# Three-bank rotation for the first two doubles' convolutions, a split source for the early shift rows, and a new vector-engine order around the first double

A Trainium2 kernel in raw Bass, reviewed for correctness before it was run.

## The reference

~~~python
import numpy as np
import jax
import jax.numpy as jnp
def _softmax(x, axis=-1):
    return jax.nn.softmax(x, axis=axis)
def _gelu(x):
    return jax.nn.gelu(x, approximate=True)
def _silu(x):
    return jax.nn.silu(x)
def _sigmoid(x):
    return jax.nn.sigmoid(x)
def _layernorm(x, axis=-1, eps=1e-05):
    m = jnp.mean(x, axis=axis, keepdims=True)
    v = jnp.var(x, axis=axis, keepdims=True)
    return (x - m) / jnp.sqrt(v + eps)
def _scatter_add(tgt, idx, src, axis=0):
    return tgt.at[idx].add(src)
def _segment_sum(src, seg, n):
    return jax.ops.segment_sum(src, seg, n)
kernel_name = 'mk_adaln_ffn_d1_seqx_r4_aed725'
def setup_inputs(seed: int=0):
    np.random.seed(seed)
    _w = jnp.asarray
    def _rec_inputs():
        import jax
        import jax.numpy as jnp
        _rk = jax.random.key(seed)
        x = -0.000125 + 0.9999 * jax.random.normal(jax.random.fold_in(_rk, 1), (32, 64, 1024), jnp.float32)
        _lenS = 64 - jax.random.randint(jax.random.fold_in(_rk, 7), (32,), 0, max(1, 64 // 4) + 1, jnp.int32)
        _lenS2 = 64 - jax.random.randint(jax.random.fold_in(_rk, 8), (32,), 0, max(1, 64 // 4) + 1, jnp.int32)
        cond_128 = 0.0061147 + 1.02565 * jax.random.normal(jax.random.fold_in(_rk, 11), (32, 128), jnp.float32)
        fside_S_0 = -0.022604 + 0.987366 * jax.random.normal(jax.random.fold_in(_rk, 12), (64,), jnp.float32)
        return (x, cond_128, fside_S_0)
    x, cond_128, fside_S_0 = _rec_inputs()
    def _L0_cond_setup():
        import jax, jax.numpy as jnp
        import numpy as np
        from jax import lax
        N, C_IN, L = (32, 64, 1024)
        C_OUT, K, GROUPS = (64, 9, 4)
        C_DIM, PAD, STRIDE = (128, 4, 1)
        key = jax.random.key(seed)
        k1, k2, k3, k4, k5 = jax.random.split(key, 5)
        x = jax.random.normal(k1, (N, C_IN, L), dtype=jnp.float32)
        c = jax.random.normal(k2, (N, C_DIM), dtype=jnp.float32)
        weight = jax.random.normal(k3, (C_OUT, C_IN // GROUPS, K), dtype=jnp.float32)
        c_weight = jax.random.normal(k4, (C_OUT, C_DIM), dtype=jnp.float32)
        bias = jax.random.normal(k5, (C_OUT,), dtype=jnp.float32)
        return {'x': x, 'c': c, 'weight': weight, 'c_weight': c_weight, 'bias': bias}
    _L0_cond_all = _L0_cond_setup()
    _L0_cond_in = {k: v for k, v in _L0_cond_all.items() if k in ('weight', 'c_weight')}
    del _L0_cond_all
    def _L0_ffn_setup():
        import jax, jax.numpy as jnp
        import numpy as np
        import math
        IN_DIM = 1024
        FEATURES = 1024
        BATCH, SEQ = (8, 512)
        key = jax.random.key(seed)
        kx, kk = jax.random.split(key)
        x = jax.random.normal(kx, (BATCH, SEQ, IN_DIM), dtype=jnp.float32)
        kernel = jax.random.randint(kk, (IN_DIM, FEATURES), 0, 2) > 0
        scale = jnp.asarray(1.0 / math.sqrt(IN_DIM), dtype=jnp.float32)
        return {'x': x, 'kernel': kernel, 'scale': scale}
    _L0_ffn_all = _L0_ffn_setup()
    _L0_ffn_in = {k: v for k, v in _L0_ffn_all.items() if k in ('kernel', 'scale')}
    del _L0_ffn_all
    return {'x': x, 'cond_128': cond_128, 'fside_S_0': fside_S_0, 'L0_cond_weight': _L0_cond_in['weight'], 'L0_cond_c_weight': _L0_cond_in['c_weight'], 'L0_ffn_kernel': _L0_ffn_in['kernel'], 'L0_ffn_scale': _L0_ffn_in['scale']}
def reference(x, cond_128, fside_S_0, L0_cond_weight, L0_cond_c_weight, L0_ffn_kernel, L0_ffn_scale):
    import jax
    import jax.numpy as jnp
    def _L0_cond_ref(x, c, weight, c_weight, bias):
        import jax, jax.numpy as jnp
        import numpy as np
        from jax import lax
        N, C_IN, L = (32, 64, 1024)
        C_OUT, K, GROUPS = (64, 9, 4)
        C_DIM, PAD, STRIDE = (128, 4, 1)
        out = lax.conv_general_dilated(x, weight, window_strides=(STRIDE,), padding=[(PAD, PAD)], dimension_numbers=('NCH', 'OIH', 'NCH'), feature_group_count=GROUPS)
        ctx = jnp.einsum('nd,od->no', c, c_weight)
        out = out + ctx[:, :, None] + bias[None, :, None]
        return out
    def _L0_ffn_ref(x, kernel, scale):
        import jax, jax.numpy as jnp
        import numpy as np
        import math
        IN_DIM = 1024
        FEATURES = 1024
        BATCH, SEQ = (8, 512)
        w = kernel.astype(x.dtype) * 2.0 - 1.0
        return scale * jnp.einsum('bsi,if->bsf', x, w)
    x = x + _L0_ffn_ref(_L0_cond_ref(x, cond_128, L0_cond_weight, L0_cond_c_weight, fside_S_0), L0_ffn_kernel, L0_ffn_scale)
    return x
_drawn_inputs = setup_inputs
def setup_inputs(seed=0):
    import zlib
    import numpy as np
    out = dict(_drawn_inputs(seed))
    spreads = {}
    factors = {}
    for name, (base, spread) in spreads.items():
        noise = np.random.default_rng([zlib.crc32(name.encode()), seed]).standard_normal(out[name].shape)
        drawn = base * np.exp(spread * noise) if base else spread * noise
        out[name] = jnp.asarray(drawn.astype(out[name].dtype))
    for name, factor in factors.items():
        out[name] = (out[name] * factor).astype(out[name].dtype)
    return out
~~~

## The kernel before

This version passed the check below.

~~~python
import concourse.bass as bass
from concourse import mybir
from contextlib import ExitStack
F32 = mybir.dt.float32
F32R = mybir.dt.float32r
ALU = mybir.AluOpType
ACT = mybir.ActivationFunctionType
P = 128
N, C, L = 32, 64, 1024
TAPS, PAD, GROUPS = 9, 4, 4
CG = C // GROUPS
B = P // CG
M = L // B
K = M // 2
PITCH = 136
BLK_PITCH = 136
PAIRS = N * C // P
DOUBLES = PAIRS // 2
SLOTS = 12
NG = 2 * GROUPS
KH = B // 2
D = 128
BANK = 512
FH = L // BANK
PIECE = BANK // 2
WARM = 14, 2
T = 2 * B
FIRST_BLOCKS = {("ACT", 0): (2, 3), ("SP", 0): (0, 1), ("POOL", 1): (4, 5), ("SP", 1): (6,), ("ACT", 1): (7,)}
FIRST_ORDER = (2, 0, 3, 1), (4, 6, 5, 7)
EARLY = 8
Q_SPLIT = 5
PLAIN = (("A12", "B21", "A"), ("A12", "B22", "B"), ("A22", "B21", "C"), ("A22", "B22", "E"), ("A11", "B11", "A"),
         ("A11", "B12", "B"), ("A21", "B11", "C"), ("A21", "B12", "E"))
CONV_AFTER = {4: 0, 6: 1}
PLAIN_SUMS = {"A": (0, 0), "B": (0, 1), "C": (1, 0), "E": (1, 1)}
PLAIN_BANK = {"P2": "B", "P1": "A", "P5": "C"}
PLAIN_DONE = {"A": 5, "B": 6, "C": 7, "E": 8}
OPERANDS = "A11", "A12", "S1", "S2", "S3", "S4", "A22"
SPLITS = {"A": ("A11", "A12"), "S12": ("S1", "S2"), "S34": ("S3", "S4"), "A22": ("A22",)}
SPLIT_OF = {k: of for of, ks in SPLITS.items() for k in ks}
PRODUCTS = "P1", "P2", "P3", "P4", "P5", "P6", "P7"
OPERAND_OF = {"P1": "A11", "P2": "A12", "P3": "S4", "P4": "A22", "P5": "S1", "P6": "S2", "P7": "S3"}
PRODUCT_OF = {operand: name for name, operand in OPERAND_OF.items()}
SIGNS_OF = {"P1": "B11", "P2": "B21", "P3": "B22", "P4": "T4", "P5": "T1", "P6": "T2", "P7": "T3"}
SUMS = {"C11_P2": (0, 0, "B"), "C11_P1": (0, 0, "A"), "C12_A": (0, 1, "A"), "C22_C": (1, 1, "C"),
        "C22_A": (1, 1, "A"), "C12_C": (0, 1, "C"), "C21_A": (1, 0, "A")}
PRODUCT_READ = {"C11_P2": "P2", "C11_P1": "P1", "C12_A": "P6", "C22_C": "P5", "C22_A": "P7", "C12_C": "P3",
                "C21_A": "P4"}
def conv_product_kernel(nc, x, cond, bias, weight, c_weight, w_bool, scale, shift_dram, out):
    x_pairs = x.rearrange("(j a) c l -> j (a c) l", a=2)
    out_pairs = out.rearrange("(j a) c l -> j (a c) l", a=2)
    ctx = ExitStack()
    with ctx:
        def sb(name, shape, dt=F32):
            return ctx.enter_context(nc.sbuf_tensor(name, shape, dt))
        def ps(name, shape):
            return ctx.enter_context(nc.psum_tensor(name, shape, F32))
        def sem(name):
            return ctx.enter_context(nc.semaphore(name))
        x_phase = [sb(f"x_phase{s}", [P, B, PITCH]) for s in range(2)]
        x_blk = [sb(f"x_blk{s}", [P, NG, BLK_PITCH]) for s in range(2)]
        y_two = [sb(f"y_two{r}", [P, 2, B, C]) for r in range(2)]
        y_sum = [sb(f"y_sum{r}", [P, 2, B, C]) for r in range(2)]
        sums = sb("sums", [P, 4, KH, 2, C])
        s_sum = {k: sums[:, n] for n, k in enumerate(("S1", "S2", "S3", "S4"))}
        hi_all = sb("hi", [P, len(OPERANDS), KH, P], F32R)
        lo_all = sb("lo", [P, len(OPERANDS), KH, P], F32R)
        hi = {k: hi_all[:, n] for n, k in enumerate(OPERANDS)}
        lo = {k: lo_all[:, n] for n, k in enumerate(OPERANDS)}
        hi["A21"], lo["A21"] = hi["S4"], lo["S4"]
        x_nat = sb("x_nat", [P, SLOTS, PAD + L + PAD])
        ident = sb("ident", [C, C])
        w_bytes = sb("w_bytes", [P, B, L], mybir.dt.uint8)
        signs = {k: sb(f"sign_{k}", [P, KH, BANK], F32R) for k in ("B11", "B21", "B22", "T1", "T2", "T3", "T4")}
        signs["B12"] = signs["T4"]
        set_0 = sb("set_0", [P, 3 * K * NG])
        set_1 = w_bytes[:, :, :].rearrange("p u f -> p (u f)").bitcast(F32)[:, 0:3 * K * NG]
        dif = [of[:, 0:2 * K * NG].rearrange("p (e b k) -> p e b k", e=2, b=NG) for of in (set_0[:, :], set_1)]
        odd = [of[:, 2 * K * NG:3 * K * NG].rearrange("p (b k) -> p b k", b=NG) for of in (set_0[:, :], set_1)]
        taps_nat = sb("taps_nat", [C, CG, TAPS])
        taps_exp = sums[0:C].rearrange("o k u a c -> o (k u a c)").rearrange("o (t c q) -> o t c q", t=T, c=CG)
        toeplitz = sb("toeplitz", [P, 3, GROUPS, B, CG])
        warm = sb("warm", [P, BANK], mybir.dt.bfloat16)
        cond_nat = sb("cond_nat", [N, D])
        cw_nat = sb("cw_nat", [C, D])
        cond_t = sb("cond_t", [D, N])
        cw_t = sb("cw_t", [D, C])
        bias_rows = sb("bias_rows", [N, C])
        ones = sb("ones", [N, P])
        early_rows = sb("early_rows", [N, EARLY, C])
        act_warm = sb("act_warm", [C, 1])
        shift_rows = sb("shift_rows", [N, C])
        shift_0 = sb("shift_0", [P, EARLY, C])
        shift = sb("shift", [P, PAIRS, C])
        scale_col = sb("scale_col", [P, 1])
        scale2_col = sb("scale2_col", [P, 1])
        ps_conv = ps("ps_conv", [P, 3, GROUPS, B, CG])
        bank = {k: ps(f"ps_{k}", [P, BANK])[:, :] for k in ("A", "B", "C")}
        ps_toep = ps("ps_toep", [P, 2, B, C])
        ps_last = ps_toep.rearrange("r s u o -> r s (u o)")
        bank["E"] = ps_last[:, 0]
        ps_small = ps_conv[:, 2].rearrange("d g u o -> d (g u o)")
        ps_cond = ps_small[:, 0:N]
        ps_cw = ps_small[:, N:N + C]
        ps_ctx = bank["B"][0:N, 0:C]
        ps_early = bank["C"][:, 0:EARLY * C]
        taps_in, small_in, bias_in, scale_in, shift_in, warm_ok = map(
            sem, ("taps_in", "small_in", "bias_in", "scale_in", "shift_in", "warm_ok"))
        table_ok, ones_ok, rows_ok = sem("table_ok"), sem("ones_ok"), sem("rows_ok")
        w_in = [sem(f"w_in{half}") for half in range(2)]
        x_first = [sem(f"x_first{j}") for j in range(4)]
        x_in = [sem(f"x_in{s}") for s in range(2)]
        blk_first = [[sem(f"blk_first{r}_{a}") for a in range(NG)] for r in range(2)]
        blk_in = [[sem(f"blk_in{s}_{h}") for h in range(2)] for s in range(2)]
        blk_early = sem("blk_early")
        y_in = [sem(f"y_in{s}") for s in range(2)]
        ident_zero, ident_ok, taps_zero, pads_ok, scale_ok, early_done, early_ok = map(
            sem, ("ident_zero", "ident_ok", "taps_zero", "pads_ok", "scale_ok", "early_done", "early_ok"))
        exp_ok, toep_done, toep_ok, small_done, small_ok, ctx_done, shift_ok, shift_out = map(
            sem, ("exp_ok", "toep_done", "toep_ok", "small_done", "small_ok", "ctx_done", "shift_ok", "shift_out"))
        both_ok = sem("both_ok")
        sign_ok = {k: sem(f"sign_ok_{k}") for k in signs}
        conv_done = [sem(f"conv_done{r}") for r in range(2)]
        y_ok = sem("y_ok")
        hi_0 = {k: sem(f"hi_0_{k}") for k in ("A11", "A12", "A21", "A22")}
        lo_0 = {k: sem(f"lo_0_{k}") for k in hi_0}
        plain_done, plain_summed = sem("plain_done"), {k: sem(f"plain_summed_{k}") for k in PLAIN_SUMS}
        phase_ok = [sem(f"phase_ok{r}") for r in range(2)]
        dif_ok = [sem(f"dif_ok{r}") for r in range(2)]
        odd_ok = [sem(f"odd_ok{r}") for r in range(2)]
        m_done = [sem(f"m{n + 1}_done") for n in range(3)]
        mid_ok, y_even_ok, y_odd_ok = map(sem, ("mid_ok", "y_even_ok", "y_odd_ok"))
        s_ok = {k: sem(f"ok_{k}") for k in s_sum}
        hi_ok = {k: sem(f"hi_ok_{k}") for k in SPLITS}
        lo_ok = {k: sem(f"lo_ok_{k}") for k in SPLITS}
        done = {k: sem(f"done_{k}") for k in PRODUCTS}
        summed = {k: sem(f"summed_{k}") for k in SUMS}
        tail_done, tail_ok = sem("tail_done"), sem("tail_ok")
        stored = [sem(f"stored{j}") for j in range(PAIRS)]
        block = ctx.enter_context(nc.Block())
        def runs(d, ahead):
            return d + ahead // 2 < DOUBLES
        def last(d):
            return d == DOUBLES - 1
        def order(d, r):
            return 2 * (d - 2) + r
        def line(d, r, lo_, hi_):
            return x_nat[:, (2 * d + r) % SLOTS, lo_:hi_]
        def row(ap, d, r):
            return ap[2 * d + r]
        def columns(f):
            return PAD + f * BANK, PAD + (f + 1) * BANK
        def wait_blocks(eng, d, r, h):
            if d == 0:
                for a in FIRST_ORDER[h]:
                    eng.wait_ge(blk_first[r][a], 16)
            elif (d, r, h) == (1, 0, 1):
                eng.wait_ge(blk_early, 16 * GROUPS)
            else:
                eng.wait_ge(blk_in[r][h], 16 * GROUPS * (d - 1 if (r, h) == (0, 1) else d))
        def to_block(eng, r, a, landed):
            i, g = a // GROUPS, a % GROUPS
            eng.dma_start(x_blk[r][:, 2 * g + i, 0:M + 1], x_phase[r][a * CG:(a + 1) * CG, :, 0:M + 1]
                          ).then_inc(landed, 16)
        def first_blocks(eng, of, r):
            eng.wait_ge(phase_ok[r], B)
            for h in range(2):
                for a in FIRST_BLOCKS.get((of, h), ()):
                    to_block(eng, r, a, blk_first[r][a])
        def first_phases(copy, q):
            return copy(x_phase[0][:, q, 0:M + 1], x_nat[:, 0, :].rearrange("r (m q) -> r q m", q=B)[:, q])
        def expand_taps(copy, lo_, hi_):
            flat_taps = sums[0:C].rearrange("o k u a c -> o (k u a c)")
            start = flat_taps[:, B - 1 + lo_ * (P - 1):]
            skewed = bass.AP(start.tensor, start.offset, [start.ap[0], [P - 1, hi_ - lo_], [P, TAPS], [B, CG]])
            return copy(skewed, taps_nat[:, :, :].rearrange("o c k -> o k c").unsqueeze(1)
                        .to_broadcast([C, hi_ - lo_, TAPS, CG]))
        def toeplitz_of(copy, s):
            return copy(toeplitz[:, s].rearrange("r g u o -> r u g o"),
                        ps_toep[:, s].rearrange("r u (g o) -> r u g o", g=GROUPS))
        def signs_in(eng, half):
            rows = slice(half * KH, (half + 1) * KH)
            eng.dma_start(w_bytes[:, rows, :], w_bool.rearrange("(m p) f -> m p f", p=B)[:, rows, :]).then_inc(w_in[half], 16)
        def operand(k):
            if k in s_sum:
                return s_sum[k]
            half = slice(0, KH) if k in ("A11", "A21") else slice(KH, B)
            return y_sum[int(k[1]) - 1][:, :, half, :].rearrange("m i u c -> m u i c")
        def group(k):
            if k == "A":
                return y_sum[0][:, :, :, :].rearrange("m i u c -> m u i c")
            if k in ("S12", "S34"):
                n = 0 if k == "S12" else 2
                return sums[:, n:n + 2].rearrange("m n u i c -> m (n u i c)")
            return operand(k)
        def parts(of, k):
            n = OPERANDS.index(SPLITS[k][0])
            both = of[:, n:n + len(SPLITS[k])]
            if k in ("S12", "S34"):
                return both.rearrange("m n u c -> m (n u c)")
            return both.rearrange("m n u (i c) -> m (n u) i c", i=2)
        def images(ap):
            return ap.rearrange("m u (i c) -> m u i c", i=2)
        @block.sync
        def _(sp):
            def load(d, r, landed):
                if 2 * d + r >= SLOTS:
                    sp.wait_ge(stored[2 * d + r - SLOTS], 16)
                sp.dma_start(line(d, r, PAD, PAD + L), row(x_pairs, d, r)).then_inc(landed, 16)
            def to_blocks(d, r):
                if d < 3:
                    sp.wait_ge(conv_done[r], 2 * d)
                else:
                    sp.wait_ge(dif_ok[r], 2 * (d - 2))
                    sp.wait_ge(odd_ok[r], d - 2)
                sp.wait_ge(phase_ok[r], B * (d + 1))
                for a in range(NG):
                    to_block(sp, r, a, blk_in[r][a // GROUPS])
            def store(d, r):
                if d == 0:
                    for k, (of, f) in PLAIN_SUMS.items():
                        if of == r:
                            sp.wait_ge(plain_summed[k], 1)
                else:
                    for k, (of, f, b) in SUMS.items():
                        if of == r and not (last(d) and k == "C21_A"):
                            sp.wait_ge(summed[k], d)
                sp.dma_start(row(out_pairs, d, r), line(d, r, PAD, PAD + L)).then_inc(stored[2 * d + r], 16)
            def store_last(d):
                for k in ("C22_C", "C22_A"):
                    sp.wait_ge(summed[k], d)
                sp.dma_start(out_pairs[2 * d + 1][:, BANK:L], line(d, 1, *columns(1))).then_inc(stored[2 * d + 1], 16)
                for piece in range(2):
                    sp.wait_ge(tail_ok, piece + 2)
                    c = piece * PIECE
                    sp.dma_start(out_pairs[2 * d + 1][:, c:c + PIECE], line(d, 1, PAD + c, PAD + c + PIECE)
                                 ).then_inc(stored[2 * d + 1], 16)
            def step(d):
                if runs(d, 4):
                    to_blocks(d + 2, 0)
                    load(d + 3, 0, x_in[0]) if runs(d, 6) else None
                    to_blocks(d + 2, 1)
                    load(d + 3, 1, x_in[1]) if runs(d, 6) else None
                store(d, 0)
                if last(d):
                    store_last(d)
                else:
                    store(d, 1)
            load(0, 0, x_first[0])
            load(0, 1, x_first[1])
            signs_in(sp, 0)
            first_blocks(sp, "SP", 0)
            first_blocks(sp, "SP", 1)
            load(1, 0, x_first[2])
            signs_in(sp, 1)
            load(1, 1, x_first[3])
            sp.wait_ge(conv_done[0], 2)
            sp.wait_ge(phase_ok[0], 2 * B)
            for a in range(GROUPS):
                to_block(sp, 0, a, blk_in[0][0])
            load(2, 0, x_in[0])
            to_blocks(1, 1)
            load(2, 1, x_in[1])
            for d in range(DOUBLES):
                step(d)
            for j in range(PAIRS - 1):
                sp.wait_ge(stored[j], 16)
            sp.wait_ge(stored[PAIRS - 1], 16 * 3)
        @block.gpsimd
        def _(pool):
            pool.dma_start(bias_rows[:, :], bias.to_broadcast([N, C])).then_inc(bias_in, 16)
            nc.gpsimd.memset(ident[:, :], 0.0).then_inc(ident_zero, 1)
            pool.wait_ge(ident_zero, 1)
            nc.gpsimd.affine_select(out=ident[:, :], in_=ident[:, :], compare_op=ALU.not_equal, fill=1.0,
                                    base=0, pattern=[[-1, C]], channel_multiplier=1).then_inc(ident_ok, 1)
            nc.gpsimd.memset(ones[:, :], 1.0).then_inc(ones_ok, 1)
            nc.gpsimd.memset(x_nat[:, :, 0:PAD], 0.0).then_inc(pads_ok, 1)
            nc.gpsimd.memset(x_nat[:, :, PAD + L:PAD + L + PAD], 0.0).then_inc(pads_ok, 1)
            pool.dma_start(scale_col[:, :], scale.to_broadcast([P, 1])).then_inc(scale_in, 16)
            first_blocks(pool, "POOL", 0)
            first_blocks(pool, "POOL", 1)
            shift_by_image = shift_dram.rearrange("a (i j o) -> (a i) j o", i=2, j=PAIRS)
            pool.wait_ge(shift_ok, 1)
            pool.dma_start(shift_by_image.rearrange("i j o -> j i o"), shift_rows[:, :]).then_inc(shift_out, 16)
            pool.wait_ge(x_first[2], 16)
            for h in range(2):
                wait_blocks(pool, 0, 0, h)
            nc.gpsimd.tensor_copy(x_phase[0][:, :, 0:M + 1],
                                  x_nat[:, 2, :].rearrange("r (m q) -> r q m", q=B)).then_inc(phase_ok[0], B)
            pool.wait_ge(conv_done[0], 2)
            pool.wait_ge(phase_ok[0], 2 * B)
            for a in range(GROUPS, NG):
                to_block(pool, 0, a, blk_early)
            pool.wait_ge(shift_out, 16)
            for i in range(2):
                pool.dma_start(shift[i * K:(i + 1) * K].rearrange("p j o -> p (j o)"),
                               shift_by_image[i:i + 1].rearrange("i j o -> i (j o)").to_broadcast([K, PAIRS * C])
                               ).then_inc(shift_in, 16)
            def differences(d, r):
                if d > 2:
                    pool.wait_ge(m_done[0], order(d - 1, r) + 1)
                    pool.wait_ge(m_done[2], order(d - 1, r) + 1)
                elif r == 1:
                    for k in ("B11", "B12", "B21", "B22", "T3"):
                        pool.wait_ge(sign_ok[k], KH)
                for h in range(2):
                    wait_blocks(pool, d, r, h)
                if r == 1:
                    pool.wait_ge(s_ok["S4"], d - 1)
                for e in range(2):
                    nc.gpsimd.tensor_tensor(dif[r][:, e], x_blk[r][:, :, e:e + M:2], x_blk[r][:, :, e + 1:e + 1 + M:2][:, :, 0:K],
                                            ALU.subtract).then_inc(dif_ok[r], 1)
            for d in range(2, DOUBLES):
                for r in range(2):
                    differences(d, r)
        @block.scalar
        def _(act):
            act.dma_start(taps_nat[:, :, :], weight).then_inc(taps_in, 16)
            act.dma_start(cond_nat[:, :], cond).then_inc(small_in, 16)
            act.dma_start(cw_nat[:, :], c_weight).then_inc(small_in, 16)
            act.wait_ge(ident_ok, 1)
            nc.scalar.copy(act_warm[:, :], ident[:, 0:1]).then_inc(table_ok, 1)
            act.wait_ge(pads_ok, 2)
            act.wait_ge(x_first[0], 16)
            first_phases(nc.scalar.copy, slice(Q_SPLIT, B)).then_inc(phase_ok[0], B - Q_SPLIT)
            first_blocks(act, "ACT", 0)
            act.wait_ge(toep_done, 1)
            toeplitz_of(nc.scalar.copy, 0).then_inc(toep_ok, 1)
            first_blocks(act, "ACT", 1)
            def sign(k):
                rows = 0 if k[1] == "2" else KH
                f = int(k[2]) - 1
                nc.scalar.activation(signs[k][:, :, :], w_bytes[:, rows:rows + KH, f * BANK:(f + 1) * BANK],
                                     ACT.Copy, bias=-0.5, scale=1.0).then_inc(sign_ok[k], KH)
            def to_phases(d, r):
                if d == 1:
                    act.wait_ge(x_first[2 + r], 16)
                else:
                    act.wait_ge(x_in[r], 16 * (d - 1))
                for h in range(2):
                    wait_blocks(act, d - 1, r, h)
                nc.scalar.copy(x_phase[r][:, :, 0:M + 1],
                               line(d, r, 0, PAD + L + PAD).rearrange("r (m q) -> r q m", q=B)).then_inc(phase_ok[r], B)
            def odd_blocks(d, r):
                if d > 2:
                    act.wait_ge(m_done[1], order(d - 1, r) + 1)
                elif r == 1:
                    for k in ("B11", "B12", "B21", "B22", "T3"):
                        act.wait_ge(sign_ok[k], KH)
                for h in range(2):
                    wait_blocks(act, d, r, h)
                nc.scalar.copy(odd[r], x_blk[r][:, :, 1:1 + M:2]).then_inc(odd_ok[r], 1)
            def to_parity(d, r):
                act.wait_ge(lo_ok["A" if r == 0 else "A22"], d - 1)
                for k in (("S2", "S3", "S4") if r == 0 else ("S1", "S3")):
                    act.wait_ge(s_ok[k], d - 1)
                for p, made in ((0, y_even_ok), (1, y_odd_ok)):
                    act.wait_ge(made, order(d, r) + 1)
                    for i in range(2):
                        act.dma_start(y_sum[r][p::2, i], y_two[r][i * K:(i + 1) * K, p]).then_inc(y_in[r], 16)
            def high_0(k):
                act.wait_ge(y_ok, 3 if k == "A12" else 4 * int(k[1]))
                nc.scalar.copy(images(hi[k]), operand(k)).then_inc(hi_0[k], 1)
            def high_part(k, d):
                if k in ("S12", "S34"):
                    for part in SPLITS[k]:
                        act.wait_ge(s_ok[part], d)
                elif d == 1:
                    act.wait_ge(y_ok, 12 if k == "A" else 16)
                else:
                    act.wait_ge(y_in[0 if k == "A" else 1], 16 * 4 * (d - 1))
                if d > 1:
                    for part in SPLITS[k]:
                        act.wait_ge(done[PRODUCT_OF[part]], d - 1)
                else:
                    act.wait_ge(plain_done, {"A": 6, "S12": 1, "S34": 8, "A22": 4}[k])
                nc.scalar.copy(parts(hi_all, k), group(k)).then_inc(hi_ok[k], 1)
            def step(d):
                high_part("A22", d)
                if runs(d, 2) and d > 1:
                    odd_blocks(d + 1, 0)
                high_part("S34", d)
                if runs(d, 2):
                    odd_blocks(d + 1, 1)
                if runs(d, 4):
                    to_phases(d + 2, 0)
                    to_phases(d + 2, 1)
                if runs(d, 2):
                    to_parity(d + 1, 0)
                    to_parity(d + 1, 1)
                    high_part("A", d + 1)
                    high_part("S12", d + 1)
            def first_double():
                act.wait_ge(w_in[0], 16)
                sign("B21")
                sign("B22")
                high_0("A12")
                high_0("A22")
                high_0("A11")
                act.wait_ge(w_in[1], 16)
                sign("B11")
                to_phases(1, 1)
                sign("B12")
                high_0("A21")
                to_phases(2, 0)
                high_part("A", 1)
                to_phases(2, 1)
                high_part("S12", 1)
                odd_blocks(2, 0)
            first_double()
            for d in range(1, DOUBLES):
                step(d)
        @block.vector
        def _(dve):
            nc.vector.memset(warm[:, :], 0.0).then_inc(warm_ok, 1)
            nc.vector.memset(taps_exp, 0.0).then_inc(taps_zero, 1)
            dve.wait_ge(pads_ok, 2)
            dve.wait_ge(x_first[0], 16)
            first_phases(nc.vector.tensor_copy, slice(0, Q_SPLIT)).then_inc(phase_ok[0], Q_SPLIT)
            dve.wait_ge(taps_zero, 1)
            dve.wait_ge(taps_in, 16)
            for half in range(2):
                expand_taps(nc.vector.tensor_copy, half * B // 2, (half + 1) * B // 2).then_inc(exp_ok, 1)
            dve.wait_ge(x_first[1], 16)
            nc.vector.tensor_copy(x_phase[1][:, :, 0:M + 1],
                                  x_nat[:, 1, :].rearrange("r (m q) -> r q m", q=B)).then_inc(phase_ok[1], B)
            dve.wait_ge(toep_done, 2)
            toeplitz_of(nc.vector.tensor_copy, 1).then_inc(toep_ok, 1)
            dve.wait_ge(small_done, 2)
            nc.vector.tensor_copy(cond_t[:, :], ps_cond).then_inc(small_ok, 1)
            nc.vector.tensor_copy(cw_t[:, :], ps_cw).then_inc(small_ok, 1)
            dve.wait_ge(ctx_done, 1)
            dve.wait_ge(bias_in, 16)
            nc.vector.tensor_tensor(shift_rows[:, :], ps_ctx, bias_rows[:, :], ALU.add).then_inc(shift_ok, 1)
            dve.wait_ge(shift_ok, 1)
            dve.wait_ge(ident_ok, 1)
            nc.vector.tensor_tensor(early_rows[:, :, :], shift_rows[:, :].unsqueeze(1).to_broadcast([N, EARLY, C]),
                                    ident[0:N, 0:EARLY].unsqueeze(2).to_broadcast([N, EARLY, C]), ALU.mult
                                    ).then_inc(rows_ok, 1)
            dve.wait_ge(early_done, 1)
            nc.vector.tensor_copy(shift_0[:, :, :].rearrange("m n o -> m (n o)"), ps_early).then_inc(early_ok, 1)
            def sign_sums(k, left, op, right, u=slice(0, KH)):
                nc.vector.tensor_tensor(signs[k][:, u, :], left, right, op).then_inc(sign_ok[k], u.stop - u.start)
            def plain(k, u=slice(0, KH)):
                return signs[k][:, u, :].bitcast(F32)
            def add_shift(d, r, i):
                dve.wait_ge(conv_done[r], 2 * d + i + 1)
                if i == 0:
                    dve.wait_ge(early_ok, 1)
                if d == 1 and i == 0:
                    for k in (("A11", "A12") if r == 0 else ("A21", "A22")):
                        dve.wait_ge(lo_0[k], 1)
                pieces = [(slice(0, B), 2)]
                if (d, r, i) == (0, 0, 1):
                    pieces = [(slice(KH, B), 1), (slice(0, KH), 1)]
                for u, halves in pieces:
                    nc.vector.tensor_tensor(
                        y_sum[r][:, i, u].rearrange("m u (g o) -> m g u o", g=GROUPS), ps_conv[:, i, :, u],
                        shift_0[:, 4 * d + 2 * r + i].rearrange("m (g o) -> m g o", g=GROUPS).unsqueeze(2)
                        .to_broadcast([P, GROUPS, u.stop - u.start, CG]), ALU.add).then_inc(y_ok, halves)
            def low_0(k):
                dve.wait_ge(hi_0[k], 1)
                nc.vector.tensor_tensor(images(lo[k]), operand(k), images(hi[k]).bitcast(F32), ALU.subtract
                                        ).then_inc(lo_0[k], 1)
            def fast_y(d, r):
                n = order(d, r)
                even, uneven = (y_two[r][:, p].rearrange("m u (g o) -> m g u o", g=GROUPS) for p in range(2))
                dve.wait_ge(m_done[1], n + 1)
                dve.wait_ge(shift_in, 32)
                if d > 2:
                    dve.wait_ge(y_in[r], 16 * 4 * (d - 2))
                nc.vector.tensor_tensor(uneven, ps_conv[:, 1],
                                        shift[:, 2 * d + r].rearrange("m (g o) -> m g o", g=GROUPS).unsqueeze(2)
                                        .to_broadcast([P, GROUPS, B, CG]), ALU.add).then_inc(mid_ok, 1)
                dve.wait_ge(mid_ok, n + 1)
                dve.wait_ge(m_done[0], n + 1)
                nc.vector.tensor_tensor(even, ps_conv[:, 0], uneven, ALU.add).then_inc(y_even_ok, 1)
                dve.wait_ge(m_done[2], n + 1)
                nc.vector.tensor_tensor(uneven, uneven, ps_conv[:, 2], ALU.subtract).then_inc(y_odd_ok, 1)
            def combine(k, d):
                left, op, right = {"S1": ("A21", ALU.add, "A22"), "S2": ("S1", ALU.subtract, "A11"),
                                   "S3": ("A11", ALU.subtract, "A21"), "S4": ("A12", ALU.subtract, "S2")}[k]
                if d == 1:
                    dve.wait_ge(toep_done, 2)
                if k in ("S1", "S3"):
                    if d == 1:
                        dve.wait_ge(y_ok, 16)
                    else:
                        for r in range(2):
                            dve.wait_ge(y_in[r], 16 * 4 * (d - 1))
                if d > 1:
                    dve.wait_ge(lo_ok[SPLIT_OF[k]], d - 1)
                for part in (left, right):
                    if part in s_ok:
                        dve.wait_ge(s_ok[part], d)
                nc.vector.tensor_tensor(operand(k), operand(left), operand(right), op).then_inc(s_ok[k], 1)
            def low_part(k, d):
                dve.wait_ge(hi_ok[k], d)
                if d > 1:
                    for part in SPLITS[k]:
                        dve.wait_ge(done[PRODUCT_OF[part]], d - 1)
                else:
                    dve.wait_ge(plain_done, {"A": 6, "S12": 1, "S34": 8, "A22": 4}[k])
                nc.vector.tensor_tensor(parts(lo_all, k), group(k), parts(hi_all, k).bitcast(F32), ALU.subtract
                                        ).then_inc(lo_ok[k], 1)
            def sum_up(k, d):
                r, f, b = SUMS[k]
                dve.wait_ge(done[PRODUCT_READ[k]], d)
                before = {"C11_P1": "C11_P2", "C22_A": "C22_C", "C12_C": "C12_A"}.get(k)
                if before:
                    dve.wait_ge(summed[before], d)
                there = line(d, r, *columns(f))
                nc.vector.scalar_tensor_tensor(there, bank[b], scale2_col[:, :], there,
                                               ALU.mult, ALU.add).then_inc(summed[k], 1)
            def finish_last(d):
                dve.wait_ge(done["P7"], d)
                there = line(d, 1, *columns(0))
                nc.vector.scalar_tensor_tensor(there, bank["A"], scale2_col[:, :], there,
                                               ALU.mult, ALU.add).then_inc(tail_ok, 1)
                dve.wait_ge(tail_ok, 1)
                for piece in range(2):
                    c = PAD + piece * PIECE
                    dve.wait_ge(tail_done, piece + 1)
                    there = line(d, 1, c, c + PIECE)
                    nc.vector.scalar_tensor_tensor(there, ps_last[:, piece, 0:PIECE], scale2_col[:, :], there,
                                                   ALU.mult, ALU.add).then_inc(tail_ok, 1)
            def plain_sum(b):
                r, f = PLAIN_SUMS[b]
                dve.wait_ge(plain_done, PLAIN_DONE[b])
                there = line(0, r, *columns(f))
                nc.vector.scalar_tensor_tensor(there, bank[b], scale2_col[:, :], there, ALU.mult, ALU.add
                                               ).then_inc(plain_summed[b], 1)
            def first_double():
                LOW, HIGH = slice(0, KH // 2), slice(KH // 2, KH)
                add_shift(0, 0, 0)
                add_shift(0, 0, 1)
                low_0("A12")
                add_shift(0, 1, 0)
                add_shift(0, 1, 1)
                dve.wait_ge(scale_in, 16)
                nc.vector.tensor_scalar(scale2_col[:, :], scale_col[:, :], 2.0, 0.0, ALU.mult, ALU.add
                                        ).then_inc(scale_ok, 1)
                low_0("A22")
                low_0("A11")
                for half in range(2):
                    dve.wait_ge(w_in[half], 16)
                sign_sums("T3", w_bytes[:, 0:KH, BANK:L], ALU.subtract, w_bytes[:, KH:B, BANK:L])
                dve.wait_ge(toep_ok, 2)
                nc.vector.tensor_tensor(toeplitz[:, 2], toeplitz[:, 0], toeplitz[:, 1], ALU.add).then_inc(both_ok, 1)
                low_0("A21")
                dve.wait_ge(sign_ok["T3"], KH)
                dve.wait_ge(sign_ok["B11"], KH)
                sign_sums("T2", plain("T3"), ALU.add, plain("B11"))
                dve.wait_ge(scale_ok, 1)
                plain_sum("A")
                dve.wait_ge(sign_ok["T2"], KH)
                dve.wait_ge(sign_ok["B22"], KH)
                sign_sums("T1", plain("B22", LOW), ALU.subtract, plain("T2", LOW), LOW)
                add_shift(1, 0, 0)
                sign_sums("T1", plain("B22", HIGH), ALU.subtract, plain("T2", HIGH), HIGH)
                add_shift(1, 0, 1)
                plain_sum("B")
                plain_sum("C")
                low_part("A", 1)
                add_shift(1, 1, 0)
                add_shift(1, 1, 1)
                for k in s_sum:
                    combine(k, 1)
                plain_sum("E")
                low_part("S12", 1)
            def last_signs(u):
                dve.wait_ge(sign_ok["B21"], KH)
                dve.wait_ge(plain_done, len(PLAIN))
                sign_sums("T4", plain("B21", u), ALU.subtract, plain("T2", u), u)
            def step(d):
                if d > 1:
                    sum_up("C21_A", d - 1)
                    combine("S3", d)
                    low_part("S12", d)
                    combine("S4", d)
                sum_up("C11_P2", d)
                sum_up("C11_P1", d)
                if runs(d, 2):
                    fast_y(d + 1, 0)
                low_part("A22", d)
                if runs(d, 2):
                    fast_y(d + 1, 1)
                if d == 1:
                    last_signs(slice(0, KH // 2))
                if last(d):
                    low_part("S34", d)
                    for k in ("C22_C", "C12_A", "C12_C", "C22_A"):
                        sum_up(k, d)
                    finish_last(d)
                else:
                    sum_up("C12_A", d)
                    low_part("S34", d)
                    if d == 1:
                        last_signs(slice(KH // 2, KH))
                    sum_up("C22_C", d)
                    sum_up("C22_A", d)
                    low_part("A", d + 1)
                    combine("S1", d + 1)
                    sum_up("C12_C", d)
                    combine("S2", d + 1)
            first_double()
            for d in range(1, DOUBLES):
                step(d)
        @block.tensor
        def _(pe):
            def keep_busy(count):
                for _ in range(count):
                    nc.tensor.matmul(bank["A"], warm[:, 0:P], warm[:, :], start=True, stop=True)
            pe.wait_ge(warm_ok, 1)
            keep_busy(WARM[0])
            pe.wait_ge(ident_ok, 1)
            pe.wait_ge(exp_ok, 2)
            for s in range(2):
                for u in range(B):
                    now = nc.tensor.transpose(ps_toep[:, s, u], taps_exp[:, B * s + u].rearrange("o c q -> o (c q)"),
                                              ident[:, :])
                now.then_inc(toep_done, 1)
            pe.wait_ge(small_in, 32)
            nc.tensor.transpose(ps_cond, cond_nat[:, :], ident[0:N, 0:N]).then_inc(small_done, 1)
            nc.tensor.transpose(ps_cw, cw_nat[:, :], ident[:, :]).then_inc(small_done, 1)
            keep_busy(WARM[1])
            def contexts():
                pe.wait_ge(small_ok, 2)
                nc.tensor.matmul(ps_ctx, cond_t[:, :], cw_t[:, :], start=True, stop=True).then_inc(ctx_done, 1)
            def early_shift():
                pe.wait_ge(ones_ok, 1)
                pe.wait_ge(rows_ok, 1)
                nc.tensor.matmul(ps_early, ones[:, :], early_rows[:, :, :].rearrange("k n o -> k (n o)"),
                                 start=True, stop=True).then_inc(early_done, 1)
            def conv(d, r):
                for h in range(2):
                    if d > 0:
                        wait_blocks(pe, d, r, h)
                    if r == 1 or d > 0:
                        pe.wait_ge(y_ok, 8 * d + 4 * r + 2 * h - 2)
                    for a in FIRST_ORDER[h]:
                        g = a - h * GROUPS
                        if d == 0:
                            pe.wait_ge(blk_first[r][a], 16)
                        for s in range(2):
                            now = nc.tensor.matmul(ps_conv[:, h, g].rearrange("m u o -> m (u o)"),
                                                   x_blk[r][:, 2 * g + h, s:s + M],
                                                   toeplitz[:, s, g].rearrange("r u o -> r (u o)"),
                                                   start=(s == 0), stop=(s == 1))
                        if (d, r, h, a) == (0, 0, 0, FIRST_ORDER[0][0]):
                            contexts()
                        if (d, r, h, a) == (0, 0, 1, FIRST_ORDER[1][0]):
                            early_shift()
                    now.then_inc(conv_done[r], 1)
            def fast_conv(d, r):
                n = order(d, r)
                if n == 0:
                    pe.wait_ge(y_ok, 16)
                    pe.wait_ge(both_ok, 1)
                for m, taps, read in ((1, 2, mid_ok), (0, 0, y_even_ok), (2, 1, y_odd_ok)):
                    if n:
                        pe.wait_ge(read, n)
                    if m == 1:
                        pe.wait_ge(odd_ok[r], d - 1)
                    else:
                        pe.wait_ge(dif_ok[r], 2 * (d - 2) + (1 if m == 0 else 2))
                    for g in range(GROUPS):
                        both = slice(2 * g, 2 * g + 2)
                        of = odd[r][:, both] if m == 1 else dif[r][:, m // 2, both]
                        now = nc.tensor.matmul(ps_conv[:, m, g].rearrange("m u o -> m (u o)"),
                                               of.rearrange("r b k -> r (b k)"),
                                               toeplitz[:, taps, g].rearrange("r u o -> r (u o)"), start=True, stop=True)
                    now.then_inc(m_done[m], 1)
            def product(k, d, dest, start, stop, free=None, before=0, c=0, signal=None):
                of = OPERAND_OF[k]
                pe.wait_ge(hi_ok[SPLIT_OF[of]], d)
                if free and (before or d > 1):
                    pe.wait_ge(summed[free], d - 1 + before)
                if d == 1 and k in PLAIN_BANK:
                    pe.wait_ge(plain_summed[PLAIN_BANK[k]], 1)
                if d == 1:
                    pe.wait_ge(sign_ok[SIGNS_OF[k]], KH)
                for part in (hi, lo):
                    if part is lo:
                        pe.wait_ge(lo_ok[SPLIT_OF[of]], d)
                    for u in range(KH):
                        now = nc.tensor.matmul(dest, part[of][:, u, :],
                                               signs[SIGNS_OF[k]][:, KH - 1 - u, c:c + dest.shape[-1]],
                                               start=start and u == 0 and part is hi,
                                               stop=stop and u == KH - 1 and part is lo, skip_group_check=True)
                now.then_inc(signal if signal else done[k], 1)
            def first_double():
                for n, (of, k, b) in enumerate(PLAIN):
                    pe.wait_ge(hi_0[of], 1)
                    pe.wait_ge(sign_ok[k], KH)
                    opens = n < 4
                    for part in (hi, lo):
                        if part is lo:
                            pe.wait_ge(lo_0[of], 1)
                        for u in range(KH):
                            now = nc.tensor.matmul(bank[b], part[of][:, u, :], signs[k][:, KH - 1 - u, :],
                                                   start=opens and u == 0 and part is hi,
                                                   stop=not opens and u == KH - 1 and part is lo, skip_group_check=True)
                    now.then_inc(plain_done, 1)
                    if n in CONV_AFTER:
                        conv(1, CONV_AFTER[n])
            def step(d):
                product("P2", d, bank["B"], True, True, "C11_P2")
                product("P1", d, bank["A"], True, False, "C21_A")
                if runs(d, 2):
                    fast_conv(d + 1, 0)
                    fast_conv(d + 1, 1)
                if last(d):
                    product("P5", d, bank["C"], True, False, "C12_C")
                    product("P6", d, bank["A"], False, False, "C11_P1", 1)
                    product("P3", d, bank["C"], False, True, "C22_C", 1)
                    product("P7", d, bank["A"], False, False, "C12_A", 1)
                else:
                    product("P6", d, bank["A"], False, False, "C11_P1", 1)
                    product("P5", d, bank["C"], True, False, "C12_C")
                    product("P7", d, bank["A"], False, False, "C12_A", 1)
                    product("P3", d, bank["C"], False, True, "C22_C", 1)
                if last(d):
                    pe.wait_ge(plain_summed["E"], 1)
                    for piece in range(2):
                        product("P4", d, ps_last[:, piece, 0:PIECE], True, True, None, 0, piece * PIECE, tail_done)
                else:
                    product("P4", d, bank["A"], False, True, "C22_A", 1)
            pe.wait_ge(toep_ok, 2)
            conv(0, 0)
            conv(0, 1)
            first_double()
            for d in range(1, DOUBLES):
                step(d)
    return nc
def kernel(x, cond_128, fside_S_0, L0_cond_weight, L0_cond_c_weight, L0_ffn_kernel, L0_ffn_scale):
    import numpy as np
    import concourse.bacc as bacc
    from concourse.bass_utils import run_bass_kernel_spmd
    nc = bacc.Bacc("TRN2", target_bir_lowering=False, num_devices=1)
    arrays = {
        "x": np.ascontiguousarray(x),
        "cond": np.ascontiguousarray(cond_128),
        "bias": np.ascontiguousarray(fside_S_0).reshape(1, C),
        "weight": np.ascontiguousarray(L0_cond_weight),
        "c_weight": np.ascontiguousarray(L0_cond_c_weight),
        "w_bool": np.ascontiguousarray(L0_ffn_kernel),
        "scale": np.ascontiguousarray(L0_ffn_scale).reshape(1, 1),
    }
    args = [nc.dram_tensor(name, a.shape, mybir.dt.from_np(a.dtype), kind="ExternalInput").ap()
            for name, a in arrays.items()]
    shift_dram = nc.dram_tensor("shift_dram", (1, N * C), F32, kind="Internal").ap()
    out = nc.dram_tensor("out", (N, C, L), F32, kind="ExternalOutput").ap()
    conv_product_kernel(nc, *args, shift_dram, out)
    r = run_bass_kernel_spmd(nc, [arrays], core_ids=[0])
    return r.results[0]["out"]
~~~

## The change

The plain convolutions of doubles 0 and 1 now rotate over all three banks of `ps_conv` instead of alternating between two, so TensorE can run one image further ahead of the shift additions. The matmul that broadcasts early shift rows covers only the four images of double 0; double 1's four rows arrive by two broadcast DMAs from `shift_dram`. The Toeplitz transposes start once the first half of the taps is expanded. On VectorE, `plain_sum("E")` and some sums move later in double 1, so that work TensorE is waiting for comes first.

~~~diff
--- before.py
+++ after.py
@@ -26,9 +26,9 @@
 WARM = 14, 2
 T = 2 * B
 FIRST_BLOCKS = {("ACT", 0): (2, 3), ("SP", 0): (0, 1), ("POOL", 1): (4, 5), ("SP", 1): (6,), ("ACT", 1): (7,)}
 FIRST_ORDER = (2, 0, 3, 1), (4, 6, 5, 7)
-EARLY = 8
+EARLY = 4
 Q_SPLIT = 5
 PLAIN = (("A12", "B21", "A"), ("A12", "B22", "B"), ("A22", "B21", "C"), ("A22", "B22", "E"), ("A11", "B11", "A"),
          ("A11", "B12", "B"), ("A21", "B11", "C"), ("A21", "B12", "E"))
 CONV_AFTER = {4: 0, 6: 1}
@@ -69,8 +69,9 @@
         lo = {k: lo_all[:, n] for n, k in enumerate(OPERANDS)}
         hi["A21"], lo["A21"] = hi["S4"], lo["S4"]
         x_nat = sb("x_nat", [P, SLOTS, PAD + L + PAD])
         ident = sb("ident", [C, C])
+        offset = sb("offset", [P, 32])
         w_bytes = sb("w_bytes", [P, B, L], mybir.dt.uint8)
         signs = {k: sb(f"sign_{k}", [P, KH, BANK], F32R) for k in ("B11", "B21", "B22", "T1", "T2", "T3", "T4")}
         signs["B12"] = signs["T4"]
         set_0 = sb("set_0", [P, 3 * K * NG])
@@ -89,9 +90,9 @@
         ones = sb("ones", [N, P])
         early_rows = sb("early_rows", [N, EARLY, C])
         act_warm = sb("act_warm", [C, 1])
         shift_rows = sb("shift_rows", [N, C])
-        shift_0 = sb("shift_0", [P, EARLY, C])
+        shift_0 = sb("shift_0", [P, 2 * EARLY, C])
         shift = sb("shift", [P, PAIRS, C])
         scale_col = sb("scale_col", [P, 1])
         scale2_col = sb("scale2_col", [P, 1])
         ps_conv = ps("ps_conv", [P, 3, GROUPS, B, CG])
@@ -115,8 +116,9 @@
         blk_early = sem("blk_early")
         y_in = [sem(f"y_in{s}") for s in range(2)]
         ident_zero, ident_ok, taps_zero, pads_ok, scale_ok, early_done, early_ok = map(
             sem, ("ident_zero", "ident_ok", "taps_zero", "pads_ok", "scale_ok", "early_done", "early_ok"))
+        next_in = sem("next_in")
         exp_ok, toep_done, toep_ok, small_done, small_ok, ctx_done, shift_ok, shift_out = map(
             sem, ("exp_ok", "toep_done", "toep_ok", "small_done", "small_ok", "ctx_done", "shift_ok", "shift_out"))
         both_ok = sem("both_ok")
         sign_ok = {k: sem(f"sign_ok_{k}") for k in signs}
@@ -149,8 +151,10 @@
         def row(ap, d, r):
             return ap[2 * d + r]
         def columns(f):
             return PAD + f * BANK, PAD + (f + 1) * BANK
+        def part(d, r, i):
+            return ps_conv[:, (4 * d + 2 * r + i) % 3]
         def wait_blocks(eng, d, r, h):
             if d == 0:
                 for a in FIRST_ORDER[h]:
                     eng.wait_ge(blk_first[r][a], 16)
@@ -291,8 +295,11 @@
             pool.wait_ge(phase_ok[0], 2 * B)
             for a in range(GROUPS, NG):
                 to_block(pool, 0, a, blk_early)
             pool.wait_ge(shift_out, 16)
+            for i in range(2):
+                pool.dma_start(shift_0[:, EARLY + i:2 * EARLY:2],
+                               shift_by_image[i:i + 1, 2:4].to_broadcast([P, 2, C])).then_inc(next_in, 16)
             for i in range(2):
                 pool.dma_start(shift[i * K:(i + 1) * K].rearrange("p j o -> p (j o)"),
                                shift_by_image[i:i + 1].rearrange("i j o -> i (j o)").to_broadcast([K, PAIRS * C])
                                ).then_inc(shift_in, 16)
@@ -437,26 +444,28 @@
             nc.vector.tensor_tensor(early_rows[:, :, :], shift_rows[:, :].unsqueeze(1).to_broadcast([N, EARLY, C]),
                                     ident[0:N, 0:EARLY].unsqueeze(2).to_broadcast([N, EARLY, C]), ALU.mult
                                     ).then_inc(rows_ok, 1)
             dve.wait_ge(early_done, 1)
-            nc.vector.tensor_copy(shift_0[:, :, :].rearrange("m n o -> m (n o)"), ps_early).then_inc(early_ok, 1)
+            nc.vector.tensor_copy(shift_0[:, 0:EARLY].rearrange("m n o -> m (n o)"), ps_early).then_inc(early_ok, 1)
             def sign_sums(k, left, op, right, u=slice(0, KH)):
                 nc.vector.tensor_tensor(signs[k][:, u, :], left, right, op).then_inc(sign_ok[k], u.stop - u.start)
             def plain(k, u=slice(0, KH)):
                 return signs[k][:, u, :].bitcast(F32)
             def add_shift(d, r, i):
                 dve.wait_ge(conv_done[r], 2 * d + i + 1)
-                if i == 0:
+                if i == 0 and d == 0:
                     dve.wait_ge(early_ok, 1)
+                elif i == 0:
+                    dve.wait_ge(next_in, 32)
                 if d == 1 and i == 0:
                     for k in (("A11", "A12") if r == 0 else ("A21", "A22")):
                         dve.wait_ge(lo_0[k], 1)
                 pieces = [(slice(0, B), 2)]
                 if (d, r, i) == (0, 0, 1):
                     pieces = [(slice(KH, B), 1), (slice(0, KH), 1)]
                 for u, halves in pieces:
                     nc.vector.tensor_tensor(
-                        y_sum[r][:, i, u].rearrange("m u (g o) -> m g u o", g=GROUPS), ps_conv[:, i, :, u],
+                        y_sum[r][:, i, u].rearrange("m u (g o) -> m g u o", g=GROUPS), part(d, r, i)[:, :, u],
                         shift_0[:, 4 * d + 2 * r + i].rearrange("m (g o) -> m g o", g=GROUPS).unsqueeze(2)
                         .to_broadcast([P, GROUPS, u.stop - u.start, CG]), ALU.add).then_inc(y_ok, halves)
             def low_0(k):
                 dve.wait_ge(hi_0[k], 1)
@@ -565,9 +574,8 @@
                 add_shift(1, 1, 0)
                 add_shift(1, 1, 1)
                 for k in s_sum:
                     combine(k, 1)
-                plain_sum("E")
                 low_part("S12", 1)
             def last_signs(u):
                 dve.wait_ge(sign_ok["B21"], KH)
                 dve.wait_ge(plain_done, len(PLAIN))
@@ -577,12 +585,16 @@
                     sum_up("C21_A", d - 1)
                     combine("S3", d)
                     low_part("S12", d)
                     combine("S4", d)
-                sum_up("C11_P2", d)
-                sum_up("C11_P1", d)
+                if d > 1:
+                    sum_up("C11_P2", d)
+                    sum_up("C11_P1", d)
                 if runs(d, 2):
                     fast_y(d + 1, 0)
+                if d == 1:
+                    sum_up("C11_P2", d)
+                    sum_up("C11_P1", d)
                 low_part("A22", d)
                 if runs(d, 2):
                     fast_y(d + 1, 1)
                 if d == 1:
@@ -594,12 +606,14 @@
                     finish_last(d)
                 else:
                     sum_up("C12_A", d)
                     low_part("S34", d)
+                    sum_up("C22_C", d)
                     if d == 1:
                         last_signs(slice(KH // 2, KH))
-                    sum_up("C22_C", d)
                     sum_up("C22_A", d)
+                    if d == 1:
+                        plain_sum("E")
                     low_part("A", d + 1)
                     combine("S1", d + 1)
                     sum_up("C12_C", d)
                     combine("S2", d + 1)
@@ -613,11 +627,13 @@
                     nc.tensor.matmul(bank["A"], warm[:, 0:P], warm[:, :], start=True, stop=True)
             pe.wait_ge(warm_ok, 1)
             keep_busy(WARM[0])
             pe.wait_ge(ident_ok, 1)
-            pe.wait_ge(exp_ok, 2)
+            pe.wait_ge(exp_ok, 1)
             for s in range(2):
                 for u in range(B):
+                    if (s, u) == (0, B // 2):
+                        pe.wait_ge(exp_ok, 2)
                     now = nc.tensor.transpose(ps_toep[:, s, u], taps_exp[:, B * s + u].rearrange("o c q -> o (c q)"),
                                               ident[:, :])
                 now.then_inc(toep_done, 1)
             pe.wait_ge(small_in, 32)
@@ -635,16 +651,16 @@
             def conv(d, r):
                 for h in range(2):
                     if d > 0:
                         wait_blocks(pe, d, r, h)
-                    if r == 1 or d > 0:
-                        pe.wait_ge(y_ok, 8 * d + 4 * r + 2 * h - 2)
+                    if 4 * d + 2 * r + h > 2:
+                        pe.wait_ge(y_ok, 2 * (4 * d + 2 * r + h - 2))
                     for a in FIRST_ORDER[h]:
                         g = a - h * GROUPS
                         if d == 0:
                             pe.wait_ge(blk_first[r][a], 16)
                         for s in range(2):
-                            now = nc.tensor.matmul(ps_conv[:, h, g].rearrange("m u o -> m (u o)"),
+                            now = nc.tensor.matmul(part(d, r, h)[:, g].rearrange("m u o -> m (u o)"),
                                                    x_blk[r][:, 2 * g + h, s:s + M],
                                                    toeplitz[:, s, g].rearrange("r u o -> r (u o)"),
                                                    start=(s == 0), stop=(s == 1))
                         if (d, r, h, a) == (0, 0, 0, FIRST_ORDER[0][0]):
~~~

## The check

The check is the build for the chip, then a run in the instruction-level simulator with its race detector on. The run must end, and the outputs must be finite and agree with the reference within bounds. The ways it can end:

A. it passes
B. a data race: two accesses to the same memory (SBUF, PSUM or DRAM) that nothing orders, a PSUM bank conflict among them
C. a semaphore race: a wait that different increments can meet, or an increment or clear that is not ordered with a wait and can change what the wait sees
D. deadlock or hang: instructions wait on each other for ever, whether the build finds the cycle, the simulator stops, or the run times out
E. NaN or inf turns up in an output or on the way
F. wrong values: finite, but they differ from the reference by more than the check allows
G. a read of memory that was never written or still holds another tile's data, or an access out of bounds
H. the build refuses the kernel: no space, an operand or instruction that the hardware rules do not allow, or a check of the builder such as low-precision accumulation
I. the chip stops the program with an error

## The review, before the run

**PSUM rotation.** With n = 4d+2r+i, `part` picks bank n % 3, giving 0,1,2,0,1,2,0,1 for n = 0..7. PE writes the bank and DVE reads it in `add_shift`, which waits `conv_done[r] >= 2d+i+1`. Each `add_shift` adds 2 to `y_ok` (1+1 for the split piece), so image n-3 has been read at `y_ok = 2(n-2)`. That is exactly `pe.wait_ge(y_ok, 2 * (4 * d + 2 * r + h - 2))`, or 2,4,6,8,10 for n = 3..7. Writer and reader use the same index.

Bank 2 was previously free of plain convolutions and holds `ps_cond` and `ps_cw`. Its first convolution is n = 2, which has no `y_ok` wait. DVE's two copies out of that bank raise `small_ok` to 2, and `contexts()` waits for it inside `conv(0, 0)`, before `conv(0, 1)`. `fast_conv` waits `y_ok >= 16` before it takes the banks over. The Trainium skill's PSUM page makes the bank and quadrant the unit of collision; here PE and DVE never hold the same bank unordered.

**Waits made weaker.** `y_ok` no longer holds `conv(0, 1)` as long. Banks B, C and E do not rely on it. The first plain products wait on `hi_0`, which follows `y_ok >= 3`, hence `early_ok` and the reads of `ps_ctx` and `ps_early`. `toep_ok >= 2` covers E.

**shift_0.** The matmul fills rows 0..3, and d = 0 indexes 0..3. DMA i writes rows 4+i and 6+i from `shift_by_image[i, 2:4]`, which are images 2j+i for j = 2,3. The reader's row is 4+2r+i, so they agree. Both sides are [128, 2, 64]. The source is read after `shift_out >= 16`. `next_in` gets 16+16, and d = 1 waits 32. The two DMAs interleave rows but share no byte. The old code already relied on strided accesses being separated exactly: ACT reads `A12` at `y_ok >= 3` while DVE writes the other half.

Pool reaches these DMAs after `conv_done[0] >= 2` and `phase_ok[0] >= 2B`. Neither depends on double 1's additions, so the new wait closes no cycle.

**Split `exp_ok`.** This deserves the least trust, since PE now reads `sums` while DVE writes it. Expansion lane v, tap k lands at 128(v+k) + 8c + 7-v. The second half has v >= 4, so its lowest element is 515. Transposes u = 0..3 read elements 0..511, which need only v <= 3. `exp_ok >= 2` comes before u = 4. The zeros precede both halves through `taps_zero`. DVE alone increments the semaphore, in order.

**Moved `plain_sum("E")`.** Bank E is not written again until the last double, after `plain_summed["E"]`. SP now blocks in `store(0, 1)` until late in DVE's step 1. Everything step 1 needs before that point comes earlier in SP's `step(0)`: `to_blocks(2, *)` and `load(3, *)`. The `low_part` calls carry their own `plain_done` waits (6, 1, 8, 4), so losing the implicit wait for 8 exposes nothing. `S1` and `S2` low slots are not used by plain products.

**Reordered sums at d = 1.** `fast_y(2, 0)` needs `fast_conv(2, 0)`, which PE issues after P2 and P1 without waiting on `summed`. Of DVE's work in step 1, `fast_conv(2, 1)` needs only `fast_y(2, 0)`. P6 then waits for `C11_P1`, already ahead of `fast_y(2, 1)` on DVE. `C22_C` before the second `last_signs` needs only P5; P4 still sees both halves of T4. No loop of waits.

**Build.** `offset` is unused and costs 128 bytes a partition; `early_rows` gives back 1024. About 137 semaphores. The outer `part` is shadowed only in helpers that loop over their own `part`; `conv` and `add_shift` see the function.

**Numerics.** Same sums; double 1's shift is now an exact copy.

Chances: A 93%, B 2.5%, C 0.7%, D 1.3%, E 0.2%, F 0.8%, G 0.5%, H 0.8%, I 0.2%.
Forecast: A

## The result

The version passed the check.

## An earlier try

An earlier version of this change failed with a data race:

~~~text
RaceCondition: Single-core race (core 0)
READ(sums) without proper synchronization with prior op WRITE(sums) which is DVE instruction #5, but this READ is only synchronized with DVE instructions through #4.
Prior Instruction I-819 : DVE TensorCopy out=[dt.float32@sums_set+515:[[2048, 64], [127, 4], [8, 144]]] in=[dt.float32@taps_nat_set:[[144, 64], [0, 4], [1, 9], [9, 16]]]  update:S[exp_ok]++1
Current Instruction I-1348 :  PE Matmult out=[dt.float32@ps_toep_set+256:[[1024, 128], [1, 64]]] in=[dt.float32@ident_set:[[64, 64], [1, 64]], dt.float32@sums_set+512:[[2048, 64], [1, 128]]] start_tensor_calc=True stop_tensor_calc=True is_transpose=True tile_size=(64, 128) tile_position=(0, 0) 
~~~

From that version to this one:

~~~diff
--- before.py
+++ after.py
@@ -628,9 +628,11 @@
             pe.wait_ge(warm_ok, 1)
             keep_busy(WARM[0])
             pe.wait_ge(ident_ok, 1)
+            pe.wait_ge(exp_ok, 1)
             for s in range(2):
-                pe.wait_ge(exp_ok, s + 1)
                 for u in range(B):
+                    if (s, u) == (0, B // 2):
+                        pe.wait_ge(exp_ok, 2)
                     now = nc.tensor.transpose(ps_toep[:, s, u], taps_exp[:, B * s + u].rearrange("o c q -> o (c q)"),
                                               ident[:, :])
                 now.then_inc(toep_done, 1)
~~~

## Which parts matter

Each of these was run through the same check:

- the change without its part at lines 295 to 441 (from `for i in range(2):`) of the kernel before: was refused by the build ("AssertionError: tensor_copy free size mismatch: AP[0] has 512 elements per partition, AP[1] has 256 elements per partition /   line 767, in kernel: conv_product_kernel(nc, *args, shift_dram, out) /   line 417, in conv_product_kernel: @block.vector")
- the change without its part at lines 617 to 646 (from `pe.wait_ge(exp_ok, 2)`) of the kernel before: read memory that it had not written, or went out of bounds ("RuntimeError: Attempt to read data for psum tensor ps_conv (id: 1) accessed memory that's partially uninitialized")

## Why

**The split wait on `exp_ok`.** The earlier try decides this place. It waited `exp_ok >= s + 1` once per `s`, so all eight transposes of `s = 0` were ordered after the first expansion alone.

The tool's race names a DVE write starting at `sums_set+515` and a PE read at `sums_set+512` of 128 elements, with output at `ps_toep_set+256`. Since 512/128 = 4 and 256/64 = 4, that read is the transpose `s = 0, u = 4`.

Element 128(v+k) + 8c + 7 - v belongs to lane v and tap k. The second expansion starts at v = 4, so its lowest element is 515. Transposes u = 0..3 read only 0..511. The final version puts `pe.wait_ge(exp_ok, 2)` under `if (s, u) == (0, B // 2):`, exactly where the two footprints first meet. One step later would leave the reported race in place.

**Writer and reader of the three banks.** With n = 4d+2r+i, both `conv` and `add_shift` call `part`, which gives bank n % 3. Images 0 and 1 sit in the same banks under the old and new rules; image 2 is the first to differ.

The run without the PE hunks kept `ps_conv[:, h, g]` as the destination while DVE read through `part`. It stopped with `psum tensor ps_conv (id: 1) accessed memory that's partially uninitialized`. That fits image 2: DVE reads bank 2, where only the 96 columns of `ps_cond` and `ps_cw` had been written. The message names no image, so the tie rests on the count.

**Reuse of a bank.** Every `add_shift` adds 2 to `y_ok`, so image n-3 has been read once `y_ok` reaches 2(n-2). `pe.wait_ge(y_ok, 2 * (4 * d + 2 * r + h - 2))` asks for 2, 4, 6, 8 and 10 at n = 3..7. At n = 3 and n = 7 a wait lower by 2 would let PE write a bank whose read is not ordered before it (not run). At n = 4..6 the read is ordered in any case, because PE has by then waited for `hi_0["A22"]`, which follows `y_ok >= 8`.

Bank 2's first convolution has no `y_ok` wait. It is ordered after DVE's copies of `ps_cond` and `ps_cw` by `pe.wait_ge(small_ok, 2)` in `contexts()`, issued inside `conv(0, 0)`. `fast_conv` takes all three banks only after `y_ok >= 16`, which is 8 images times 2.

**Shift rows.** The early matmul and its copy fill rows 0..3. DMA i fills rows 4+i and 6+i from `shift_by_image[i:i + 1, 2:4]`, which are images 4+i and 6+i. Reader row 4+2r+i is the same image.

The DMAs start after `shift_out >= 16`, and `dve.wait_ge(next_in, 32)` is the sum of both. Waiting 16 would not prove that either had landed (not run). The run without that part was refused on 512 against 256 elements in the copy. It shows that `EARLY = 4` and the copy's slice belong together, and it does not test the DMA ordering.

**The new DVE order.** At d = 1, PE issues P2, P1, `fast_conv(2, 0)`, `fast_conv(2, 1)`, then P6. DVE runs `fast_y(2, 0)`, then `C11_P2` and `C11_P1`, and only later `fast_y(2, 1)`. P6's wait on `C11_P1` therefore points back to something DVE can reach.

Bank E is not written again until the last double, behind `pe.wait_ge(plain_summed["E"], 1)`. The `low_part` calls and `last_signs` keep their own `plain_done` waits, so moving `plain_sum("E")` removes no needed order.

**Not settled.** No run isolates the `y_ok` formula, the `next_in` count or the moved sums; for those, the pass and the counts stand alone. Whether the reordering saves time is not shown.

## On a chip

The Trainium skill's PSUM page makes a collision a matter of bank and quadrant, and here TensorE and VectorE can work on different banks of `ps_conv` at the same time. For the plain convolutions the code orders each bank by `conv_done` and `y_ok`, with `small_ok` ahead of bank 2's first one, but no chip run is shown. Speed on the chip is also open.

## The review in hindsight

The forecast was right. The deciding step was to name the split `exp_ok` as the place deserving least trust and to work it out in elements: "so its lowest element is 515. Transposes u = 0..3 read elements 0..511". The earlier try raced on a write from 515 and a read from 512, just past that range, so the review had found the exact boundary that the final wait must respect.

The bank rotation was closed with the same care, by listing the waits 2, 4, 6, 8, 10 against images 3..7 and by noticing that bank 2's first convolution is held back through `contexts()`. The run with the PE hunks left out fits this: with only the reader indexing through `part`, the check failed on `ps_conv`.

No real flaw shows. The moved sums were argued from issue order and the waits, and the shown runs add only the pass itself.

## What to carry to other kernels

When one wait on a whole producer is split into waits on its parts, compute the lowest address the later part writes and the highest address each consumer instruction reads. The finer wait must come no later than the first consumer in issue order whose range reaches that address and shares a byte with what the later part writes, which need not be a loop boundary of the consumer. Check too that the semaphore's count cannot be met before that part is done, and in PSUM compare banks and quadrants instead of addresses. When a buffer's rotation changes, move the writer's index, the reader's index and the reuse wait together, and look for other tenants of the newly used bank.
